# Audio encoder block: convolution, biased attention and quantized gated feed-forward

A Trainium2 kernel in raw Bass, and a series of changes to it. Each change is traced through the code, then its result is given.

The first block runs 16 sequences through convolution, normalisation and attention as a software pipeline: each engine walks its own step order, and semaphore counts order the engines. While it runs, weights are split into high and low fp16 parts, some of them after a transpose on the tensor engine: `hi_of` runs on the scalar engine and `lo_of` on the vector engine. The second block computes 16 gate tiles and 16 up tiles in the order `SEQ`, with products alternating between PSUM banks 0 to 2 and 3 to 5. Between gate products it transposes the remaining feed-forward weights, the `late` groups, into `turned(j)`, which is bank 6 or 7; `late_high` and then `late_low` read each bank, and the next transpose into it waits on `ff_lo`. The gate and up tiles are then quantized, multiplied and sent through the down projection, while the sync engine moves spilled tiles and results.

## The inputs

The reference program's inputs, by name, type and shape:

~~~text
x: float32 [16, 256, 128]
L0_tok_W: float32 [256, 640]
L0_tok_b: float32 [256]
L0_tok_gamma: float32 [256]
L0_tok_beta: float32 [256]
L0_tok_running_mean: float32 [256]
L0_tok_running_var: float32 [256]
L0_attn_Wq: float32 [256, 256]
L0_attn_Wk: float32 [256, 256]
L0_attn_Wv: float32 [256, 256]
L0_attn_Wo: float32 [256, 256]
L0_attn_bo: float32 [256]
L0_attn_rel_emb: float32 [32, 16]
L0_ffn_w_gate: float32 [768, 256]
L0_ffn_w_up: float32 [768, 256]
L0_ffn_w_down: float32 [256, 768]
~~~

## The kernel

This version passes the check below. Parts that the changes do not touch are left out, as marked.

~~~python
import math
from contextlib import ExitStack
import numpy as np
import concourse.bass as bass
from concourse import mybir
F32, F16, BF16 = mybir.dt.float32, mybir.dt.float16, mybir.dt.bfloat16
I16, U16, I32 = mybir.dt.int16, mybir.dt.uint16, mybir.dt.int32
ALU = mybir.AluOpType
ACT = mybir.ActivationFunctionType
X = mybir.AxisListType.X
ABSMAX = bass.bass_isa.ReduceOp.absmax
B, T, D = 16, 256, 128
CTX = 5
N = T - CTX + 1
TT = N // 2
C = 256
H, DH = 16, 16
KT = C // 128
NP = 256
G = 4
INNER, MT = 768, 6
BUCKETS, MAXDIST = 32, 128
LINE = TT - 1 + N
MASKED = -3.0e38
EPS = 1e-5
QMAX, WQMAX, BLOCK = 32767.0, 7.0, 32
FLOOR = 1e-12
CH, UW = 8, 3 * 2 * N
P1_ROWS, P2_ROWS = 65, 66
TWO_ONES = float(np.ones(2, np.float16).view(np.float32)[0])
W_CONV, W_Q, W_K, W_V, W_O, W_GATE, W_UP, W_DOWN = range(8)
# ... lines 32 to 38 left out
def diagonals():
    eye, anti = np.eye(128, dtype=np.float32), np.zeros((128, TT), np.float32)
    anti[:TT] = np.eye(TT, dtype=np.float32)[::-1]
    return np.concatenate([eye, anti], axis=1)
def audio_tower(nc, x, cw, cb, gamma, beta, rmean, rvar, wq, wk, wv, wo, bo, rel, wg, wu, wd, hot, eyes, out):
    with ExitStack() as ctx:
        def sb(name, shape, dt=F32, scope=None):
            return (scope or ctx).enter_context(nc.sbuf_tensor(name, shape, dt))
        def sem(name):
            return ctx.enter_context(nc.semaphore(name))
        ps = ctx.enter_context(nc.psum_tensor("ps", [128, 8, 512], F32))
        line_t = nc.dram_tensor("line_t", (H, LINE), F32)
        line_n = nc.dram_tensor("line_n", (H, LINE), BF16)
        res = nc.dram_tensor("res", (B, TT, 2 * C), F32)
        up_raw = nc.dram_tensor("up_raw", (CH, 2, 128, UW), F32)
        identf = sb("identf", [128, 128])
        x2t = sb("x2t", [128, B, KT, N])
        wscale = sb("wscale", [128, 8])
        winv = sb("winv", [128, 8])
        wgT = sb("wgT", [128, 2, KT, INNER], F16)
        wuT = sb("wuT", [128, 2, KT, INNER], F16)
        wdT = sb("wdT", [128, 2, MT, C], F16)
        amax_x = sb("amax_x", [128, B])
        names = """nhalf_set ff_in0 ff_in1 ff_in2 biasN_in cw_in w_loaded wspread ff_in ffT_ps ff_hi ff_lo consts wamax wall wpow winv_s wdq_s wdq_i wdq_w wT_ps wT_hi wT_lo wabs lines_ps lines_sb
            lines_dram bias_in flipT_ps biasT_r vec_ready vec_in ident anti_in pool_init dve_init act_init
            x_in xT_ps xh_r xl_r conv_ps u_r relu_r v1_r h_r hb_r bns_r mv_r ve_r rstd_r nb_r xn_r
            xnT_ps xnh_r xnl_r q_ps k_ps v_ps qh_r ql_r kh_r kl_r va_r stack_in
            p1_ps mx_r mT_ps mneg_r mneg_in p2_ps sb_r exp_r pv_ps osb_r oT_ps rc_r on_r onT_ps onh_r onl_r
            wo_ps h2_r spilled bns2_r mv2_r ve2_r rstd2_r nb2_r nm2_r nm_r xn2_r x2T_ps x2_r ax_r
            xi_r xqh_r xq_r ag_r ared par sc_r ap_r ao_r oq_r oh_r ol_r
            g_ps g_r u_ps raw_r au_r gq_r sig_r sq_r p_r g2_r uq_r o_r""".split()
        names += [f"raw_out{i}" for i in range(5)] + [f"raw_in{i}" for i in range(11)]
        names += [n + str(i) for n in "dn_ps h_in y_r y_out".split() for i in range(4)]
        S = {n: sem(n) for n in names}
        def wait(eng, name, count):
            if isinstance(count, int) and count <= 0:
                return
            eng.wait_ge(S[name], count)
        def from_zero(eng, end, body):
            body(0)
            with eng.Fori(1, end) as i:
                body(i)
        def unregistered(eng, b):
            if not isinstance(b, int):
                eng.wait_ge(S["ident"], 2)
        def valued(eng, count):
            return count if isinstance(count, int) else eng.compute_val(count)
        pa = ctx.enter_context(ExitStack())
        def sba(name, shape, dt=F32):
            return sb(name, shape, dt, pa)
# ... lines 89 to 105 left out
        FF, NB = MT * C, MT * C // BLOCK
        FF_AT = 4000
# ... lines 108 to 134 left out
        LATE = 4 * 2 * C
# ... lines 136 to 147 left out
        def bcast(v):
            return bass.AP(v.tensor, v.offset, [[0, 128], [1, C]])
        def ff_view(i):
            return ff_n[i].rearrange("p (m c) -> p m c", m=MT if i < 2 else 2)
        blocks = []
# ... lines 153 to 172 left out
        def heads(km, i):
            if i < 2:
                return sq_n[:, i, km // 2, :].rearrange("p (s m r) -> p m r s", s=8, m=2)[:, km % 2]
            return sq_n[:, i, km // 2, km % 2 * 128:km % 2 * 128 + 128]
        def square(w, part, km, i):
            cols = w[:, part, km // 2, km % 2 * 128:km % 2 * 128 + 128]
            return cols.rearrange("p (r s) -> p r s", s=8) if i < 2 else cols
        def spread(pe, first, end, bank, at):
            pe.wait_ge(S["wamax"], end)
            for i in range(first, end):
                last = nc.tensor.transpose(ps[:, bank, at + (i - first) * 128:at + (i - first + 1) * 128],
                                           wam[:, i:i + 1].broadcast_to([128, 128]), identf[:])
            last.then_inc(S["wspread"], 1)
        def power(dve, first, end, nth, bank, at):
            cols = slice(first, end)
            dve.wait_ge(S["wspread"], nth)
            nc.vector.tensor_reduce(wal[:, cols],
                                    ps[:, bank, at:at + (end - first) * 128].rearrange("p (i n) -> p i n", n=128),
                                    X, ALU.max).then_inc(S["wall"], 1)
            dve.wait_ge(S["wall"], nth)
            nc.vector.tensor_scalar(wal[:, cols], wal[:, cols], 1e-30, None, ALU.max).then_inc(S["wpow"], 1)
            dve.wait_ge(S["wpow"], 3 * nth - 2)
            nc.vector.tensor_scalar(wal[:, cols].bitcast(I32), wal[:, cols].bitcast(I32), 0x7F800000, None,
                                    ALU.bitwise_and).then_inc(S["wpow"], 1)
            dve.wait_ge(S["wpow"], 3 * nth - 1)
            nc.vector.tensor_scalar(wscale[:, cols], wal[:, cols], 1.0 / 64, None, ALU.mult).then_inc(S["wpow"], 1)
            dve.wait_ge(S["wpow"], 3 * nth)
            nc.vector.reciprocal(winv[:, cols], wscale[:, cols]).then_inc(S["winv_s"], 1)
        def hi_of(act, j):
            if j < len(banks):
                hi, n = bank_dst(banks[j], 0)
                act.wait_ge(S["wT_ps"], j + 1)
                nc.scalar.activation(hi, ps[:, 2 + j, 0:128 * n], ACT.Copy, scale=winv[:, 0:1]
                                     ).then_inc(S["wT_hi"], 1)
                return
            i = j - len(banks)
            for km in range(2 * KT):
                nc.scalar.activation(square((wqT, wkT, wvT, woT)[i], 0, km, i), heads(km, i), ACT.Copy,
                                     scale=winv[:, 1 + i:2 + i]).then_inc(S["wT_hi"], 1)
        def lo_of(dve, j):
            if j < len(banks):
                hi, n = bank_dst(banks[j], 0)
                lo, _ = bank_dst(banks[j], 1)
                dve.wait_ge(S["wT_hi"], j + 1)
                nc.vector.scalar_tensor_tensor(lo, ps[:, 2 + j, 0:128 * n], winv[:, 0:1], hi, ALU.mult, ALU.subtract
                                               ).then_inc(S["wT_lo"], 1)
                return
            i = j - len(banks)
            w = (wqT, wkT, wvT, woT)[i]
            dve.wait_ge(S["wT_hi"], len(banks) + 4 * i + 4)
            for km in range(2 * KT):
                nc.vector.scalar_tensor_tensor(square(w, 1, km, i), heads(km, i), winv[:, 1 + i:2 + i],
                                               square(w, 0, km, i), ALU.mult, ALU.subtract).then_inc(S["wT_lo"], 1)
        LO_CONV = len(banks)
        LO_Q, LO_K, LO_V, LO_O = (LO_CONV + 4 * (i + 1) for i in range(4))
        def sp_first(sp):
            sp.dma_start(hot_s, hot).then_inc(S["consts"], 16)
            sp.dma_start(rel_s, rel).then_inc(S["consts"], 16)
            sp.dma_start(cw_n, cw.rearrange("(o p) k -> p o k", p=128)).then_inc(S["cw_in"], 16)
            load_x(sp, 0)
            for i, w in enumerate(sq_dram):
                sp.dma_start(sq_n[:, i], w.rearrange("(k p) c -> p k c", p=128)).then_inc(S["w_loaded"], 16)
            sp.wait_ge(S["lines_sb"], 4)
            sp.dma_start(line_t.ap(), lt_s).then_inc(S["lines_dram"], 16)
            sp.dma_start(line_n.ap(), ln_s).then_inc(S["lines_dram"], 16)
            sp.wait_ge(S["lines_dram"], 32)
            sp.dma_start(biasN[0:TT], bass.AP(line_n, 0, [[1, TT], [LINE, H], [1, N]])).then_inc(S["biasN_in"], 16)
            sp.dma_start(flipT[0:TT], bass.AP(line_t, 0, [[1, TT], [LINE, H], [1, N]])).then_inc(S["bias_in"], 16)
            sp.dma_start(ff_view(0), ff_dram[0]).then_inc(S["ff_in0"], 16)
        def pool_first(pool):
            for t in qS:
                nc.gpsimd.memset(t[:].rearrange("p h n -> p (h n)").bitcast(F32), 0.0).then_inc(S["pool_init"], 1)
            pool.wait_ge(S["vec_in"], 96)
            nc.gpsimd.tensor_scalar(vec[:, 1, :], vec[:, 1, :], EPS, 1.0, ALU.add, ALU.mult
                                    ).then_inc(S["vec_ready"], 1)
            pool.wait_ge(S["nhalf_set"], 3)
            pool.wait_ge(S["vec_ready"], 1)
            nc.gpsimd.tensor_tensor(vec[:, 1, :], vec[:, 1, :], nhalf[:, 0:1].broadcast_to([128, C]), ALU.pow
                                    ).then_inc(S["vec_ready"], 1)
            pool.wait_ge(S["vec_ready"], 2)
            nc.gpsimd.tensor_tensor(bc[:, 1, :], bc[:, 1, :], vec[:, 1, :], ALU.mult).then_inc(S["vec_ready"], 1)
            pool.wait_ge(S["vec_ready"], 3)
            nc.gpsimd.tensor_tensor(vec[:, 0, :], vec[:, 0, :], bc[:, 1, :], ALU.mult).then_inc(S["vec_ready"], 1)
            pool.wait_ge(S["vec_ready"], 4)
            nc.gpsimd.tensor_tensor(bc[:, 2, :], bc[:, 2, :], vec[:, 0, :], ALU.subtract).then_inc(S["vec_ready"], 1)
            pool.wait_ge(S["vec_ready"], 5)
        def dve_first(dve):
            nc.vector.memset(nhalf[:], -0.5).then_inc(S["nhalf_set"], 1)
            nc.vector.memset(epsc[:], EPS).then_inc(S["nhalf_set"], 1)
            nc.vector.memset(minus[:], -1.0).then_inc(S["nhalf_set"], 1)
            nc.vector.memset(lt_s[:, 0:TT - 1], MASKED).then_inc(S["lines_sb"], 1)
            nc.vector.memset(ln_s[:, N:LINE], MASKED).then_inc(S["lines_sb"], 1)
            for t in kS:
                nc.vector.memset(t[:].rearrange("p h n -> p (h n)").bitcast(F32), TWO_ONES
                                 ).then_inc(S["dve_init"], 1)
            for t in (qh, ql, kh, kl):
                nc.vector.memset(t[:, :, N:NP], 0.0).then_inc(S["dve_init"], 1)
            nc.vector.memset(mneg[:, N:NP], 0.0).then_inc(S["dve_init"], 1)
            dve.wait_ge(S["lines_ps"], 2)
            nc.vector.tensor_copy(lt_s[:, TT - 1:LINE], ps[0:H, 0, TT - 1:LINE]).then_inc(S["lines_sb"], 1)
            nc.vector.tensor_copy(ln_s[:, 0:N], ps[0:H, 1, 0:N]).then_inc(S["lines_sb"], 1)
            dve.wait_ge(S["cw_in"], 16)
            nc.vector.tensor_reduce(wam[:, 0:1], cw_n.rearrange("p a b -> p (a b)"), X, ALU.max,
                                    apply_absolute_value=True).then_inc(S["wamax"], 1)
            dve_step(dve, -3, 1)
            power(dve, 0, 1, 1, 4, 256)
            dve.wait_ge(S["winv_s"], 1)
            for j in range(len(banks)):
                lo_of(dve, j)
            dve.wait_ge(S["w_loaded"], 64)
            for i in range(4):
                nc.vector.tensor_reduce(wam[:, 1 + i:2 + i], sq_n[:, i].rearrange("p a b -> p (a b)"), X,
                                        ALU.max, apply_absolute_value=True).then_inc(S["wamax"], 1)
            dve.wait_ge(S["anti_in"], 16)
            nc.vector.tensor_copy(antib[0:TT], anti[0:TT]).then_inc(S["dve_init"], 1)
            power(dve, 1, 5, 2, 5, 0)
            dve.wait_ge(S["winv_s"], 2)
            nc.vector.tensor_scalar(qks[:, 0:1], wscale[:, W_Q:W_Q + 1], DH ** -0.5, None, ALU.mult
                                    ).then_inc(S["dve_init"], 1)
            nc.vector.tensor_copy(qks[:, 1:2], wscale[:, W_K:W_K + 1]).then_inc(S["dve_init"], 1)
            for t in va:
                nc.vector.memset(t[:, :, :, DH:32], 1.0).then_inc(S["dve_init"], 1)
            lo_of(dve, len(banks))
            dve.wait_ge(S["vec_in"], 96)
        def act_first(act):
            act.dma_start(identf[:], eyes[:, 0:128]).then_inc(S["ident"], 16)
            act.dma_start(anti, eyes[:, 128:128 + TT]).then_inc(S["anti_in"], 16)
            for i, v in enumerate(vec_dram):
                dst = bc[:, i, :] if i < 4 else vec[:, i - 4, :]
                act.dma_start(dst, bcast(v)).then_inc(S["vec_in"], 16)
            act_step(act, -3, 1)
            act.wait_ge(S["winv_s"], 1)
            for j in range(len(banks)):
                hi_of(act, j)
            act.wait_ge(S["winv_s"], 2)
            for j in range(2):
                hi_of(act, len(banks) + j)
        def pe_first(pe):
            pe.wait_ge(S["consts"], 32)
            for i in range(2):
                nc.tensor.matmul(ps[0:H, i, 0:LINE], rel_s, hot_s[:, i * LINE:(i + 1) * LINE],
                                 start=True, stop=True).then_inc(S["lines_ps"], 1)
            pe.wait_ge(S["ident"], 16)
            pe.wait_ge(S["cw_in"], 16)
            for j, group in enumerate(banks):
                for n, g in enumerate(group):
                    last = nc.tensor.transpose(ps[:, 2 + j, n * 128:(n + 1) * 128], g[0], identf[:])
                last.then_inc(S["wT_ps"], 1)
            pe_step(pe, -3, 1)
            spread(pe, 0, 1, 4, 256)
            spread(pe, 1, 5, 5, 0)
        OB, MB = 4, 6
        def pieces(kind, off, first, end):
            return [(kind, off, n) for n in range(first, end)]
        P2, P1 = pieces("P2", 0, 0, 12), pieces("P1", 1, 0, 12)
        PE_ORDER = [P2[0], ("k", 1, 0), ("k", 1, 1), P2[1], ("conv", 2, 0), ("PV", -1, 3), P2[2], P2[3],
# ... lines 329 to 334 left out
        DVE_ORDER = [P2[0], P2[1], ("kl", 1), P2[2], P2[3], P2[4], P2[5], ("on", -1, 0), P1[0], ("on", -1, 1),
# ... lines 336 to 338 left out
        ACT_ORDER = [P2[0], ("kh", 1), P2[1], ("osb", -1, 3), P2[2], P2[3], P2[4], P2[5], ("osb", 0, 0),
                     ("relu", 2), ("onh", -1), ("xn", 2), ("va", 1), ("xh", 3), ("xnh", 2), ("osb", 0, 1), ("xn2", -1),
                     P2[6], ("mneg", 1), P2[7], P2[8], ("x2", -1), P2[9], ("qh", 2), P2[10], ("osb", 0, 2), P2[11]]
        FF_BANKS = len(ff_banks)
        FF_T = [((0, P1[3]), (0, ("relu", 2)), (0, P1[4])), ((0, P1[6]), (0, ("va", 1)), (0, P1[8])),
                ((0, P2[7]), (0, P2[7]), (0, P2[8]))]
        FF_BANK = [1, 1, 0]
        FF_OSB = [0, 0, 1]
        FF_PV = {(0, 1): 2, (0, 2): 3}
        FF_DVE = {(-2, ("u", 2)): [("wlo", 0, 1)], (-2, ("stats", 2)): [("wlo", 0, 2)], (-1, P1[2]): [("wlo", 0, 3)],
                  (-1, ("ql", 2)): [("ffabs", 0), ("ffdq", 0, 0)], (0, P2[1]): [("ffpow", 0)]}
        FF_ACT = {(-2, ("relu", 2)): [("whi", 0, 2)],
                  (-1, ("kh", 1)): [("whi", 0, 3)] + [("flipT", 0, i) for i in range(4)],
                  (-1, ("relu", 2)): [("flipT", 0, i) for i in range(4, 8)]}
        FF_PE = {(0, P2[0]): [("ffspread", 0, 0)]}
# ... lines 354 to 367 left out
        MISC = [[("conv", "u_r", 1, 1, 2), ("v", "va_r", 1, 1, 1), ("xnT", "xnl_r", 1, 1, 2),
# ... lines 369 to 374 left out
        PIECES = [st for st in PE_ORDER if st[0] in ("P1", "P2")]
        score_bank = {(kind, n): i % 4 for i, (kind, off, n) in enumerate(PIECES)}
        def runs(b, off):
            return not isinstance(b, int) or 0 <= b + off < B
# ... lines 379 to 397 left out
        def piece_heads(n):
            g, j = n // 3, n % 3
            if j == 2:
                return range(4 * g, 4 * g + 4), TT
            return range(4 * g + 2 * j, 4 * g + 2 * j + 2), N
# ... lines 403 to 409 left out
        def pe_step(pe, b, par):
            odd = 1 - par
            for st in step_order(PE_ORDER, FF_PE, b):
# ... lines 413 to 481 left out
                elif name == "v":
                    if part == 0:
                        if isinstance(c, int) and c == 0:
                            wait(pe, "wT_lo", LO_V)
                        misc_free(pe, name, b)
                    rows = slice(part * TT, (part + 1) * TT)
# ... lines 488 to 492 left out
                elif name == "P1":
                    if part == 0:
                        if isinstance(c, int) and c == 0:
                            wait(pe, "dve_init", INIT)
                            wait(pe, "biasN_in", 16)
                        wait(pe, "stack_in", 96 * (c + 1))
                    score_free(pe, st, b)
# ... lines 500 to 527 left out
                elif name == "PV":
                    g, vc = part, va[odd if off else par]
                    if isinstance(c, int):
                        wait(pe, "ff_lo", FF_PV.get((c, g), 0))
                    wait(pe, "exp_r", 12 * c + 3 * (g + 1))
                    wait(pe, "va_r", c + 1)
# ... lines 534 to 560 left out
                elif name == "wo":
                    if part == 0:
                        if isinstance(c, int) and c == 0:
                            wait(pe, "wT_lo", LO_O)
                        wait(pe, "onh_r", c + 1)
                        wait(pe, "onl_r", c + 1)
# ... lines 567 to 575 left out
                    misc_free(pe, name, b)
                    for k in range(KT):
                        for t in range(2):
                            last = nc.tensor.transpose(bank[:, k * N + t * TT:k * N + (t + 1) * TT],
                                                       xn2[0:TT, t, k * 128:(k + 1) * 128], identf[0:TT, 0:TT])
                    last.then_inc(S["x2T_ps"], 1)
        def misc(stage):
            return ps[:, misc_bank[stage], :]
        def whole(ap):
            return ap[:].rearrange("p k n -> p (k n)")
        def hall_of(c):
            return hall[0:TT, c, :] if isinstance(c, int) else hall[0:TT, bass.ds(c, 1), :].rearrange("p a n -> p (a n)")
        def x2t_of(c):
            return x2t[:, c] if isinstance(c, int) else x2t[:, bass.ds(c, 1)].rearrange("p a k n -> p (a k) n")
        def ff_largest(dve, i):
            dve.wait_ge(S[f"ff_in{i}"], 16)
            nc.vector.tensor_reduce(ff_s[i], ff_n[i].rearrange("p (a b) -> p a b", b=BLOCK), X, ALU.max,
                                    apply_absolute_value=True).then_inc(S["wabs"], 1)
            dve.wait_ge(S["wabs"], i + 1)
            nc.vector.tensor_reduce(wam[:, 5 + i:6 + i], ff_s[i], X, ALU.max).then_inc(S["wamax"], 1)
            dve.wait_ge(S["wamax"], 6 + i)
            nc.vector.tensor_scalar(ff_s[i], ff_s[i], 1.0 / WQMAX, FLOOR, ALU.mult, ALU.max).then_inc(S["wdq_s"], 1)
            dve.wait_ge(S["wdq_s"], 2 * i + 1)
            nc.vector.reciprocal(ff_r[i], ff_s[i]).then_inc(S["wdq_s"], 1)
        def ff_integers(dve, i):
            v = ff_n[i].rearrange("p (a b) -> p a b", b=BLOCK)
            vi = ff_i[i].rearrange("p (a b) -> p a b", b=BLOCK)
            dve.wait_ge(S["wdq_s"], 2 * i + 2)
            nc.vector.tensor_tensor(vi, v, ff_r[i].unsqueeze(2).broadcast_to([128, NB, BLOCK]), ALU.mult
                                    ).then_inc(S["wdq_i"], 1)
            dve.wait_ge(S["wdq_i"], i + 1)
            nc.vector.tensor_tensor(v, vi, ff_s[i].unsqueeze(2).broadcast_to([128, NB, BLOCK]), ALU.mult
                                    ).then_inc(S["wdq_w"], 1)
        def dve_step(dve, b, par):
            for st in step_order(DVE_ORDER, FF_DVE, b):
# ... lines 611 to 622 left out
                elif name == "fflo":
                    group = ff_banks[st[2]]
                    dve.wait_ge(S["ff_hi"], st[2] + 1)
                    nc.vector.scalar_tensor_tensor(bank_dst(group, 1)[0], ps[:, OB + FF_BANK[st[2]], :],
                                                   winv[:, group[0][4]:group[0][4] + 1], bank_dst(group, 0)[0],
                                                   ALU.mult, ALU.subtract).then_inc(S["ff_lo"], 1)
                elif name == "P2":
                    n = st[2]
# ... lines 631 to 633 left out
                    if isinstance(c, int) and c == 0 and n == 0:
                        wait(dve, "biasT_r", H // 2)
                    nc.vector.tensor_tensor(sbr[0:TT, n % 4].rearrange("p (h w) -> p h w", w=w),
                                            ps[0:TT, score_bank[name, n], 0:2 * N].rearrange("p (h w) -> p h w", w=w),
# ... lines 638 to 816 left out
        def load_x(sp, c):
            unregistered(sp, c)
            wait(sp, "xT_ps", c)
            src = x[c] if isinstance(c, int) else x[bass.ds(c, 1)].rearrange("a t d -> (a t) d")
            sp.dma_start(xin[:], src.rearrange("(a p) d -> p a d", p=128)).then_inc(S["x_in"], 16)
# ... lines 822 to 852 left out
        INIT = 2 + 2 + 4 + 1 + 1 + 2
        with nc.Block() as block:
            @block.tensor
            def _(pe):
                pe_first(pe)
                for b in range(-2, 2):
                    pe_step(pe, b, b % 2)
                with pe.Fori(1, 6) as k:
                    for par in range(2):
                        pe_step(pe, 2 * k + par, par)
                for b in range(12, 17):
                    pe_step(pe, b, b % 2)
            @block.vector
            def _(dve):
                dve_first(dve)
                for b in range(-2, 2):
                    dve_step(dve, b, b % 2)
                with dve.Fori(1, 6) as k:
                    for par in range(2):
                        dve_step(dve, 2 * k + par, par)
                for b in range(12, 17):
                    dve_step(dve, b, b % 2)
            @block.scalar
            def _(act):
                act_first(act)
                for b in range(-2, 2):
                    act_step(act, b, b % 2)
                with act.Fori(1, 6) as k:
                    for par in range(2):
                        act_step(act, 2 * k + par, par)
                for b in range(12, 17):
                    act_step(act, b, b % 2)
            @block.gpsimd
            def _(pool):
                pool_first(pool)
                for b in range(-2, 2):
                    pool_step(pool, b, b % 2)
                with pool.Fori(1, 6) as k:
                    for par in range(2):
                        pool_step(pool, 2 * k + par, par)
                for b in range(12, 17):
                    pool_step(pool, b, b % 2)
            @block.sync
            def _(sp):
                sp_first(sp)
                for b in range(-2, 2):
                    sp_step(sp, b, b % 2)
                with sp.Fori(1, 6) as k:
                    for par in range(2):
                        sp_step(sp, 2 * k + par, par)
                for b in range(12, 17):
                    sp_step(sp, b, b % 2)
                sp.wait_ge(S["spilled"], 16 * B)
        pa.close()
        TL = 2 * CH
# ... lines 908 to 916 left out
        def small(dve, ins):
            done[0] += 1
            ins.then_inc(S["sc_r"], 1)
            dve.wait_ge(S["sc_r"], done[0])
        def least(dve, unit, to):
            small(dve, nc.vector.reciprocal(col["t"], col[unit]))
            small(dve, nc.vector.tensor_scalar(col[to], col["t"], FLOOR, None, ALU.mult))
        def step_of(dve, name, least_step, s, inv):
            small(dve, nc.vector.tensor_scalar(col[s], col[name], 1.0 / QMAX, least_step, ALU.mult, ALU.max))
            small(dve, nc.vector.reciprocal(col[inv], col[s]))
            scalars_at[inv] = done[0]
        def times(dve, to, a, b):
            small(dve, nc.vector.tensor_tensor(col[to], col[a], b, ALU.mult))
        SPREAD = ["ax", "ag", "au", "ap", "ao"]
        def spread_at(name):
            i = SPREAD.index(name)
            return ps[:, 6 + i // 4, i % 4 * 128:(i % 4 + 1) * 128]
        def over_partitions(pe, name):
            wait(pe, "ared", SPREAD.index(name) + 1)
            nc.tensor.transpose(spread_at(name), col[name].broadcast_to([128, 128]), identf[:]).then_inc(S["par"], 1)
        def gathered(dve, name):
            wait(dve, "par", SPREAD.index(name) + 1)
            small(dve, nc.vector.tensor_reduce(col["p" + name], spread_at(name), X, ALU.max))
        XC = 2 * KT * N
        xf = x2t[:].rearrange("p b k n -> p (b k n)")
        xq = xf.bitcast(F16)
        SEQ = [("g", t) for t in range(TL - 2)] + [("u", 0), ("g", TL - 2), ("u", 1), ("g", TL - 1)]
        SEQ += [("u", t) for t in range(2, TL)]
        place = {what: i for i, what in enumerate(SEQ)}
        def product(kind, t):
            w, c, hf, half = wgT if kind == "g" else wuT, t // 2, t % 2, place[kind, t] % 2
            for j in range(3):
                m = slice((3 * hf + j) * 128, (3 * hf + j + 1) * 128)
                i = 0
                for wp, xp in ((0, 0), (0, 1), (1, 0)):
                    for k in range(KT):
                        at = c * 2 * XC + xp * XC + k * 2 * N
                        last = nc.tensor.matmul(ps[:, 3 * half + j, 0:2 * N], w[:, wp, k, m], xq[:, at:at + 2 * N],
                                                start=(i == 0), stop=(i == 5))
                        i += 1
            return last
        def banks_of(kind, t):
            half = place[kind, t] % 2
            return ps[:, 3 * half:3 * half + 3, 0:2 * N]
        def banks_free(pe, kind, t):
            if place[kind, t] >= 2:
                before, n = SEQ[place[kind, t] - 2]
                wait(pe, "g_r" if before == "g" else "raw_r", n + 1)
        def three_rows(ap):
            return ap.rearrange("p (j n) -> p j n", j=3)
        RING, KEPT = 5, 5
# ... lines 968 to 974 left out
        SPILLED = TL - KEPT
        away = [xf[:, i * UW:(i + 1) * UW] for i in range(5)]
        TURN = list(range(TL - 1, SPILLED - 1, -1)) + list(range(SPILLED))
        def raw_of(n):
            t = TURN[n]
            if t >= SPILLED:
                return raw[t % RING]
            if t < 5:
                return away[t]
            return raw[TURN[t - 5] % RING] if t < 10 else away[0]
        def uq_slot(n):
            return gq[(n + 1) % 3][:]
        def uq_free(eng, n):
            if n < 3:
                wait(eng, "p_r", TL - 2 + n)
            else:
                wait(eng, "o_r", n - 2)
        def raw_there(eng, n):
            if TURN[n] < SPILLED:
                wait(eng, f"raw_in{TURN[n]}", 16)
# ... lines 995 to 1007 left out
        def turned(j):
            return ps[:, 6 + j % 2, :]
        hin = [xf[:, UW + i * 2 * C:UW + (i + 1) * 2 * C] for i in range(4)]
        y = [xf[:, 3 * UW + i * 2 * C:3 * UW + (i + 1) * 2 * C] for i in range(4)]
        def pieces_of(c):
            if c == 0:
                return [(m, m + 1) for m in range(MT)]
            return [(0, 3), (3, 6)]
        def pieces_before(c):
            return sum(len(pieces_of(i)) for i in range(c))
        def part(t, m, e):
            return t[:, m:e].rearrange("p m n -> p (m n)")
        def o_part(c, m, e):
            return gat[:, 2 * c + m // 3, m % 3 * 2 * N:(m % 3 + e - m) * 2 * N]
        with nc.Block() as block:
            @block.vector
            def _(dve):
# ... lines 1025 to 1027 left out
                def integers(c):
                    wait(dve, "xq_r", c)
                    nc.vector.tensor_scalar(xi.rearrange("p (k b n) -> p k b n", k=KT, b=2),
                                            x2t[:, 2 * c:2 * c + 2].rearrange("p b k n -> p k b n"),
                                            col["inv_x"], None, ALU.mult).then_inc(S["xi_r"], 1)
                    wait(dve, "xqh_r", c + 1)
                    nc.vector.tensor_tensor(xq[:, c * 2 * XC + XC:(c + 1) * 2 * XC], xi,
                                            xq[:, c * 2 * XC:c * 2 * XC + XC], ALU.subtract).then_inc(S["xq_r"], 1)
                def largest_gate(t):
                    wait(dve, "g_r", t + 1)
                    nc.vector.tensor_reduce(amax[:, 0, t:t + 1], gat[:, t], X, ALU.max,
                                            apply_absolute_value=True).then_inc(S["ag_r"], 1)
# ... lines 1040 to 1042 left out
                def largest_up(t):
                    wait(dve, "raw_r", t + 1)
                    nc.vector.tensor_reduce(amax[:, 1, t:t + 1], raw[t % RING], X, ALU.max,
                                            apply_absolute_value=True).then_inc(S["au_r"], 1)
                def late_low(j):
                    group = late[j]
                    dve.wait_ge(S["ff_hi"], first_late + j + 1)
                    nc.vector.scalar_tensor_tensor(bank_dst(group, 1)[0], turned(j),
                                                   winv[:, group[0][4]:group[0][4] + 1], bank_dst(group, 0)[0],
                                                   ALU.mult, ALU.subtract).then_inc(S["ff_lo"], 1)
                def up_and_down(c):
                    if c == 0:
                        ff_largest(dve, 1)
                        ff_largest(dve, 2)
                    elif c == 1:
                        power(dve, 6, 8, 4, 7, 256)
                        times(dve, "unit_u", "step_x", wscale[:, W_UP:W_UP + 1])
                        least(dve, "unit_u", "least_u")
                        ff_integers(dve, 1)
                    elif c == 2:
                        ff_integers(dve, 2)
                for c in range(CH - 1):
                    integers(c + 1)
                    largest_gate(2 * c)
                    up_and_down(c)
                    if 0 <= 2 * c - 5 < len(late):
                        late_low(2 * c - 5)
                    largest_gate(2 * c + 1)
                    if 0 <= 2 * c - 4 < len(late):
                        late_low(2 * c - 4)
                largest_up(0)
                largest_gate(TL - 2)
                largest_up(1)
                largest_gate(TL - 1)
                wait(dve, "ag_r", TL)
                nc.vector.tensor_reduce(col["ag"], amax[:, 0], X, ALU.max).then_inc(S["ared"], 1)
                gathered(dve, "ag")
                step_of(dve, "pag", col["least_g"], "step_g", "inv_g")
                times(dve, "size_g", "step_g", col["unit_g"])
                scalars_at["size_g"] = done[0]
                largest_up(2)
                small(dve, nc.vector.tensor_scalar(col["unit_p"], col["size_g"], 1.0 / 65536, None, ALU.mult))
                least(dve, "unit_p", "least_p")
                for t in range(TL):
                    wait(dve, "sq_r", t + 1)
# ... lines 1088 to 1109 left out
                def largest_o(n):
                    wait(dve, "o_r", n + 1)
                    nc.vector.tensor_reduce(amax[:, 3, n:n + 1], gat[:, TURN[n]], X, ALU.max,
                                            apply_absolute_value=True).then_inc(S["ao_r"], 1)
# ... lines 1114 to 1144 left out
                    low(c)
                    finish(c - 1)
                finish(CH - 1)
            @block.tensor
            def _(pe):
                over_partitions(pe, "ax")
                for kind, t in SEQ:
                    if kind == "g":
                        wait(pe, "xq_r", t // 2 + 1)
                    elif t == 0:
                        wait(pe, "ff_lo", first_late + len(late))
                    banks_free(pe, kind, t)
                    product(kind, t).then_inc(S["g_ps" if kind == "g" else "u_ps"], 1)
                    if (kind, t) == ("g", 2):
                        spread(pe, 6, 8, 7, 256)
                    elif kind == "g" and 5 <= t < 5 + len(late):
                        j = t - 5
                        wait(pe, "wdq_w", 2 + j // (len(late) // 2))
                        wait(pe, "wall", 4)
                        wait(pe, "ff_lo", first_late + j - 1)
                        for n, g in enumerate(late[j]):
                            last = nc.tensor.transpose(turned(j)[:, n * 128:(n + 1) * 128], g[0], identf[:])
                        last.then_inc(S["ffT_ps"], 1)
                    elif (kind, t) == ("u", 2):
                        over_partitions(pe, "ag")
                over_partitions(pe, "au")
                over_partitions(pe, "ap")
                over_partitions(pe, "ao")
                for c in range(CH):
                    par = c % 2
                    for bb in range(2):
                        s = 2 * par + bb
                        wait(pe, f"y_r{s}", c // 2)
                        for t in range(2):
                            rows = slice(bb * N + t * TT, bb * N + (t + 1) * TT)
                            for m in range(MT):
                                if bb == 0 and t == 0:
                                    for i, (first, _) in enumerate(pieces_of(c)):
                                        if first == m:
                                            wait(pe, "ol_r", pieces_before(c) + i + 1)
                                for i, (o, w) in enumerate(((oh, 0), (ol, 0), (oh, 1))):
                                    last = nc.tensor.matmul(ps[0:TT, s, t * C:(t + 1) * C], o[par][:, m, rows],
                                                            wdT[:, w, m], start=(m == 0 and i == 0),
                                                            stop=(m == MT - 1 and i == 2))
                        last.then_inc(S[f"dn_ps{s}"], 1)
            @block.scalar
            def _(act):
                def high(c):
                    wait(act, "xi_r", c + 1)
                    nc.scalar.activation(xq[:, c * 2 * XC:c * 2 * XC + XC], xi, ACT.Copy).then_inc(S["xqh_r"], 1)
                def keep(t):
                    wait(act, "g_ps", t + 1)
                    nc.scalar.activation(three_rows(gat[:, t]), banks_of("g", t), ACT.Copy).then_inc(S["g_r"], 1)
                def late_high(j):
                    group = late[j]
                    act.wait_ge(S["winv_s"], 4)
                    act.wait_ge(S["ffT_ps"], first_late + j + 1)
                    nc.scalar.activation(bank_dst(group, 0)[0], turned(j), ACT.Copy,
                                         scale=winv[:, group[0][4]:group[0][4] + 1]).then_inc(S["ff_hi"], 1)
                def take(t):
                    wait(act, "u_ps", t + 1)
                    if t >= RING:
                        wait(act, "au_r", t - RING + 1)
                        wait(act, f"raw_out{t % RING}", 16 * (t // RING))
                    nc.scalar.activation(three_rows(raw[t % RING]), banks_of("u", t), ACT.Copy
                                         ).then_inc(S["raw_r"], 1)
                high(0)
                nc.scalar.activation(sig[0][:, 0:1], wscale[:, 0:1], ACT.Sigmoid)
                for c in range(CH - 1):
                    high(c + 1)
                    for t in (2 * c, 2 * c + 1):
                        keep(t)
                        if 5 <= t < 5 + len(late):
                            late_high(t - 5)
                take(0)
                keep(TL - 2)
                take(1)
                keep(TL - 1)
                take(2)
                wait(act, "sc_r", scalars_at["size_g"])
                for t in range(TL):
                    wait(act, "p_r", t - 2)
                    nc.scalar.activation(gq[t % 3][:], gat[:, t], ACT.Copy, scale=col["inv_g"]
                                         ).then_inc(S["gq_r"], 1)
                    wait(act, "gq_r", t + 1)
                    wait(act, "sq_r", t - 1)
                    nc.scalar.activation(sig[t % 2][:], gq[t % 3][:], ACT.Sigmoid, scale=col["size_g"]
                                         ).then_inc(S["sig_r"], 1)
                    if t + 3 < TL:
# ... lines 1234 to 1256 left out
                        if i == 0 and c >= 2:
                            for bb in range(2):
                                wait(act, f"dn_ps{2 * (c % 2) + bb}", c // 2)
                        nc.scalar.activation(part(oh[c % 2], m, e), part(oq[c % 2], m, e), ACT.Copy
                                             ).then_inc(S["oh_r"], 1)
            @block.gpsimd
            def _(pool):
                for t in range(TL):
                    wait(pool, "sig_r", t + 1)
                    wait(pool, "p_r", t - 1)
                    nc.gpsimd.tensor_scalar(sq[t % 2][:], sig[t % 2][:], 65536.0, 0.0, ALU.mult, ALU.add
                                            ).then_inc(S["sq_r"], 1)
            @block.sync
            def _(sp):
                for i in (1, 2):
                    sp.dma_start(ff_view(i), ff_dram[i]).then_inc(S[f"ff_in{i}"], 16)
                for t in range(SPILLED):
                    wait(sp, "raw_r", t + 1)
                    sp.dma_start(up_raw.ap()[t // 2, t % 2], raw[t % RING]).then_inc(S[f"raw_out{t % RING}"], 16)
                wait(sp, "u_ps", TL)
                for t in range(SPILLED):
                    wait(sp, f"raw_out{t % RING}", 16 * (t // RING + 1))
                    if t >= 5:
                        wait(sp, "uq_r", t - 4 if t < 10 else TURN.index(0) + 1)
                    n = TURN.index(t)
                    sp.dma_start(raw_of(n), up_raw.ap()[t // 2, t % 2]).then_inc(S[f"raw_in{t}"], 16)
                def load(k, s):
                    if k == 0:
                        wait(sp, "uq_r", TURN.index(2) + 1)
                    else:
                        wait(sp, f"y_r{s}", k)
                    sp.dma_start(hin[s][0:TT], res.ap()[4 * k + s]).then_inc(S[f"h_in{s}"], 16)
                def store(k, s):
                    wait(sp, f"y_r{s}", k + 1)
                    sp.dma_start(out[4 * k + s].rearrange("(t p) c -> p t c", p=TT),
                                 y[s][0:TT].rearrange("p (t c) -> p t c", t=2)).then_inc(S[f"y_out{s}"], 16)
                for s in range(4):
                    load(0, s)
                for k in range(CH // 2):
                    for s in range(4):
                        store(k, s)
                        if k < CH // 2 - 1:
                            load(k + 1, s)
                for s in range(4):
                    wait(sp, f"y_out{s}", 16 * (CH // 2))
def kernel(x, L0_tok_W, L0_tok_b, L0_tok_gamma, L0_tok_beta, L0_tok_running_mean, L0_tok_running_var, L0_attn_Wq,
# ... lines 1303 to 1311 left out
    for name, a in given.items():
        arrays["in_" + name] = np.ascontiguousarray(a)
        args[name] = nc.dram_tensor("in_" + name, arrays["in_" + name].shape, F32, kind="ExternalInput").ap()
    out = nc.dram_tensor("out", (B, N, C), F32, kind="ExternalOutput").ap()
# ... lines 1316 to 1319 left out
~~~

## The check

Each version is built for the chip and then run in the instruction-level simulator with its race detector on. The run must end, and the outputs must be finite and agree with the reference within bounds. A version can fail by a data race (a PSUM bank conflict among them), a semaphore race, a deadlock, NaN or inf, wrong values, a read of memory that it has not written, or a refusal by the build. The simulator fills memory that was never written with NaN and refuses most reads of bytes that still belong to an earlier tile.

## Change 1, to the kernel above

~~~diff
--- before.py
+++ after.py
@@ -1061,15 +1061,14 @@
                         ff_integers(dve, 1)
                     elif c == 2:
                         ff_integers(dve, 2)
+                    elif c < 6:
+                        late_low(2 * (c - 3))
+                        late_low(2 * (c - 3) + 1)
                 for c in range(CH - 1):
                     integers(c + 1)
                     largest_gate(2 * c)
                     up_and_down(c)
-                    if 0 <= 2 * c - 5 < len(late):
-                        late_low(2 * c - 5)
                     largest_gate(2 * c + 1)
-                    if 0 <= 2 * c - 4 < len(late):
-                        late_low(2 * c - 4)
                 largest_up(0)
                 largest_gate(TL - 2)
                 largest_up(1)
@@ -1212,10 +1211,11 @@
                 nc.scalar.activation(sig[0][:, 0:1], wscale[:, 0:1], ACT.Sigmoid)
                 for c in range(CH - 1):
                     high(c + 1)
-                    for t in (2 * c, 2 * c + 1):
-                        keep(t)
-                        if 5 <= t < 5 + len(late):
-                            late_high(t - 5)
+                    keep(2 * c)
+                    keep(2 * c + 1)
+                    if 3 <= c < 6:
+                        late_high(2 * (c - 3))
+                        late_high(2 * (c - 3) + 1)
                 take(0)
                 keep(TL - 2)
                 take(1)
~~~

The change moves the `late_low` calls in pairs into `up_and_down` and issues `late_high` in pairs after `keep(2 * c + 1)`, leaving the transposes where they were. Two things are to be checked: whether the product `keep(2 * c + 1)` needs precedes any transpose whose `ff_lo` wait depends on the following `late_high`, and whether each `turned(j)` bank keeps its contents until `late_high` and `late_low` have read it.

The transposes keep `j = t - 5`, and each iteration issues `product(kind, t)` before its transposes. Group 2 follows product 7 and waits for `ff_lo` at `first_late + 1`. `keep(7)` needs `g_ps` at 8, which product 7 has already given. `late_high(0)` and `late_high(1)` then need groups 0 and 1, issued after products 5 and 6 on counts up to `first_late`. `late_low(0)` and `late_low(1)` follow in `up_and_down(3)`, after `largest_gate(6)`, so the waits of groups 2 and 3 are met.

Groups 4 and 5 need `late_low(2)` and `late_low(3)`, hence `keep(9)` and product 9. Product 9 precedes group 4 in the stream. The last pair runs at c = 5, behind `keep(11)`, and product 11 precedes the `("u", 0)` wait for `first_late + len(late)`.

Groups j and j + 2 share bank `6 + j % 2`. Group j + 2 waits for `ff_lo` at `first_late + j + 1`, added when `late_low(j)` completes. `late_low(j)` waits for `ff_hi` at the same number, so `late_high(j)` has finished as well. Each bank holds its contents through both reads.

Verdict: it passes the check.

Result: the version passed the check.

## Change 2, on top of change 1

~~~diff
--- before.py
+++ after.py
@@ -59,8 +59,8 @@
         wuT = sb("wuT", [128, 2, KT, INNER], F16)
         wdT = sb("wdT", [128, 2, MT, C], F16)
         amax_x = sb("amax_x", [128, B])
-        names = """nhalf_set ff_in0 ff_in1 ff_in2 biasN_in cw_in w_loaded wspread ff_in ffT_ps ff_hi ff_lo consts wamax wall wpow winv_s wdq_s wdq_i wdq_w wT_ps wT_hi wT_lo wabs lines_ps lines_sb
-            lines_dram bias_in flipT_ps biasT_r vec_ready vec_in ident anti_in pool_init dve_init act_init
+        names = """nhalf_set biasN_in cw_in w_loaded wspread wdq_f ff_in var_in rstd_out ffT_ps ff_hi ff_lo consts wamax wall wpow winv_s wdq_s wdq_i wdq_w wT_ps wT_hi wT_lo wabs lines_ps lines_sb
+            lines_dram bias_in anti_r antib_r flipT_ps flipN_ps biasT_r biasN_r vec_ready vec_in ident anti_in pool_init dve_init act_init
             x_in xT_ps xh_r xl_r conv_ps u_r relu_r v1_r h_r hb_r bns_r mv_r ve_r rstd_r nb_r xn_r
             xnT_ps xnh_r xnl_r q_ps k_ps v_ps qh_r ql_r kh_r kl_r va_r stack_in
             p1_ps mx_r mT_ps mneg_r mneg_in p2_ps sb_r exp_r pv_ps osb_r oT_ps rc_r on_r onT_ps onh_r onl_r
@@ -238,7 +238,7 @@
             sp.wait_ge(S["lines_dram"], 32)
             sp.dma_start(biasN[0:TT], bass.AP(line_n, 0, [[1, TT], [LINE, H], [1, N]])).then_inc(S["biasN_in"], 16)
             sp.dma_start(flipT[0:TT], bass.AP(line_t, 0, [[1, TT], [LINE, H], [1, N]])).then_inc(S["bias_in"], 16)
-            sp.dma_start(ff_view(0), ff_dram[0]).then_inc(S["ff_in0"], 16)
+            sp.dma_start(ff_view(0), ff_dram[0]).then_inc(S["ff_in"], 16)
         def pool_first(pool):
             for t in qS:
                 nc.gpsimd.memset(t[:].rearrange("p h n -> p (h n)").bitcast(F32), 0.0).then_inc(S["pool_init"], 1)
@@ -588,7 +588,7 @@
         def x2t_of(c):
             return x2t[:, c] if isinstance(c, int) else x2t[:, bass.ds(c, 1)].rearrange("p a k n -> p (a k) n")
         def ff_largest(dve, i):
-            dve.wait_ge(S[f"ff_in{i}"], 16)
+            dve.wait_ge(S["ff_in"], 16 * (i + 1))
             nc.vector.tensor_reduce(ff_s[i], ff_n[i].rearrange("p (a b) -> p a b", b=BLOCK), X, ALU.max,
                                     apply_absolute_value=True).then_inc(S["wabs"], 1)
             dve.wait_ge(S["wabs"], i + 1)
@@ -1156,8 +1156,8 @@
                     product(kind, t).then_inc(S["g_ps" if kind == "g" else "u_ps"], 1)
                     if (kind, t) == ("g", 2):
                         spread(pe, 6, 8, 7, 256)
-                    elif kind == "g" and 5 <= t < 5 + len(late):
-                        j = t - 5
+                    elif kind == "g" and 4 <= t < 4 + len(late):
+                        j = t - 4
                         wait(pe, "wdq_w", 2 + j // (len(late) // 2))
                         wait(pe, "wall", 4)
                         wait(pe, "ff_lo", first_late + j - 1)
@@ -1269,7 +1269,7 @@
             @block.sync
             def _(sp):
                 for i in (1, 2):
-                    sp.dma_start(ff_view(i), ff_dram[i]).then_inc(S[f"ff_in{i}"], 16)
+                    sp.dma_start(ff_view(i), ff_dram[i]).then_inc(S["ff_in"], 16)
                 for t in range(SPILLED):
                     wait(sp, "raw_r", t + 1)
                     sp.dma_start(up_raw.ap()[t // 2, t % 2], raw[t % RING]).then_inc(S[f"raw_out{t % RING}"], 16)
~~~

The change counts the three `ff_view` loads on one semaphore, `ff_in`, edits the semaphore names, and moves each `late` transpose one gate tile earlier. Two things are to be checked: whether `ff_in` at `16 * (i + 1)` proves that load `i` itself has landed, and whether the product `keep(2 * c + 1)` needs precedes any transpose whose `ff_lo` wait depends on the following `late_high`.

`sp_first` issues load 0, which brings `ff_in` to 16. In the second block `for i in (1, 2):` issues loads 1 and 2 back to back with no wait between them, both adding 16 to `ff_in`. `ff_largest(dve, 1)` waits for 32. The Trainium skill's page "DMA: Bandwidth & Descriptors" says up to 16 engines each add 1 as their data lands, and that two transfers in flight on one semaphore can fill each other's count. So 16 + 12 from load 1 + 4 from load 2 makes 32 with four engines of load 1 still writing. The `tensor_reduce` then reads `ff_n[1]` before it has landed; a chip can reduce stale bytes. This wait is a semaphore race.

The transposes now use `j = t - 4`, which is a second fault. Group 2 precedes product 7 and waits for `late_low(0)`, which needs `late_high(0)`, which stands behind `keep(7)` and so product 7. The race is met first: `ff_largest(dve, 1)` runs in `up_and_down(0)`, before the `integers(3)` that product 6 awaits through `xq_r` at 4.

Verdict: it fails with a semaphore race.

Result: the version failed with a semaphore race.

~~~text
SemaphoreRace: DVE (I-4986) waits for semaphore $106 ff_in >= 32, which can be met by SP (I-7143) (incremented it to 32) and also by SP (I-7144) (incremented it to 48): on hardware the wait may pass after either.
~~~

## Change 3, on top of change 1

~~~diff
--- before.py
+++ after.py
@@ -238,7 +238,7 @@
             sp.wait_ge(S["lines_dram"], 32)
             sp.dma_start(biasN[0:TT], bass.AP(line_n, 0, [[1, TT], [LINE, H], [1, N]])).then_inc(S["biasN_in"], 16)
             sp.dma_start(flipT[0:TT], bass.AP(line_t, 0, [[1, TT], [LINE, H], [1, N]])).then_inc(S["bias_in"], 16)
-            sp.dma_start(ff_view(0), ff_dram[0]).then_inc(S["ff_in0"], 16)
+            sp.dma_start(ff_view(0), ff_dram[0]).then_inc(S["ff_in"], 16)
         def pool_first(pool):
             for t in qS:
                 nc.gpsimd.memset(t[:].rearrange("p h n -> p (h n)").bitcast(F32), 0.0).then_inc(S["pool_init"], 1)
@@ -588,7 +588,7 @@
         def x2t_of(c):
             return x2t[:, c] if isinstance(c, int) else x2t[:, bass.ds(c, 1)].rearrange("p a k n -> p (a k) n")
         def ff_largest(dve, i):
-            dve.wait_ge(S[f"ff_in{i}"], 16)
+            dve.wait_ge(S["ff_in"], 16 * (i + 1))
             nc.vector.tensor_reduce(ff_s[i], ff_n[i].rearrange("p (a b) -> p a b", b=BLOCK), X, ALU.max,
                                     apply_absolute_value=True).then_inc(S["wabs"], 1)
             dve.wait_ge(S["wabs"], i + 1)
@@ -1156,8 +1156,8 @@
                     product(kind, t).then_inc(S["g_ps" if kind == "g" else "u_ps"], 1)
                     if (kind, t) == ("g", 2):
                         spread(pe, 6, 8, 7, 256)
-                    elif kind == "g" and 5 <= t < 5 + len(late):
-                        j = t - 5
+                    elif kind == "g" and 4 <= t < 4 + len(late):
+                        j = t - 4
                         wait(pe, "wdq_w", 2 + j // (len(late) // 2))
                         wait(pe, "wall", 4)
                         wait(pe, "ff_lo", first_late + j - 1)
@@ -1269,7 +1269,7 @@
             @block.sync
             def _(sp):
                 for i in (1, 2):
-                    sp.dma_start(ff_view(i), ff_dram[i]).then_inc(S[f"ff_in{i}"], 16)
+                    sp.dma_start(ff_view(i), ff_dram[i]).then_inc(S["ff_in"], 16)
                 for t in range(SPILLED):
                     wait(sp, "raw_r", t + 1)
                     sp.dma_start(up_raw.ap()[t // 2, t % 2], raw[t % RING]).then_inc(S[f"raw_out{t % RING}"], 16)
~~~

The change replaces `ff_in0`, `ff_in1` and `ff_in2` with cumulative counts on `ff_in`, and issues each `late` transpose one gate tile earlier. Two things are to be checked: whether every transpose's `ff_lo` wait can be met without a product queued behind it on the tensor engine, and whether `ff_largest` reads `ff_n[i]` only after all of that load's bytes have landed.

With `j = t - 4`, the transposes of group 2 follow the product of gate tile 6 and wait for `ff_lo` at `first_late + 1`. That count comes from `late_low(0)`, which waits on `late_high(0)`. The scalar engine issues `late_high(0)` only after `keep(7)`, whose `g_ps` count of 8 needs product 7, queued behind group 2. This is a closed circle.

The vector engine reaches `ff_largest(dve, 1)` earlier, in `up_and_down(0)`: product 6 needs `xq_r` at 4, from the `integers(3)` that comes two trips later. There `dve.wait_ge(S["ff_in"], 16 * (i + 1))` asks for 32. Load 0 gave 16, and the sync engine issues loads 1 and 2 consecutively on the same semaphore, with no wait between.

The Trainium skill's page "DMA: Bandwidth & Descriptors" states that each engine of a transfer adds its own 1, and that a later transfer's increments can satisfy an earlier one's count. Ten from load 1 and six from load 2 reach 32 while part of `ff_n[1]` is unwritten. The wait does not identify load 1, on a chip as well: a semaphore race, met before the circle.

Verdict: it fails with a semaphore race.

Result: the version failed with a semaphore race.

~~~text
SemaphoreRace: DVE (I-4986) waits for semaphore $108 ff_in >= 32, which can be met by SP (I-7143) (incremented it to 32) and also by SP (I-7144) (incremented it to 48): on hardware the wait may pass after either.
~~~
